# A change to a kernel

A Trainium2 kernel in Tile. Each change is traced through the code before it is run; then its result is given, and at the end why.

## The inputs

From the reference program:

~~~python
kernel_name = 'mk_recurrent_d1_jaxref_r4_987214'
_drawn_inputs = setup_inputs
def setup_inputs(seed: int=0):
    np.random.seed(seed)
    _w = jnp.asarray
    def _L0_attn_setup():
        import jax, jax.numpy as jnp
        import numpy as np
        import math
        FACTOR = 1
        key = jax.random.key(seed)
        x = jax.random.normal(key, (8, 128, 1024), dtype=jnp.float32)
        return {'x': x}
    _L0_attn_in = _L0_attn_setup()
    def _L0_ffn_setup():
        import jax, jax.numpy as jnp
        import numpy as np
        LORA_SCALING = 1.0 / 2.0
        def _qlora_linear(x, wq, A, B):
            w = jnp.tile(wq, (1, 4))
            base = x @ w.T
            lora = x @ A.T @ B.T
            return base + lora * LORA_SCALING
        key = jax.random.key(seed)
        ks = jax.random.split(key, 10)
        d, h, r = (1024, 2752, 2)
        return {'x': jax.random.normal(ks[0], (16, 1, d), dtype=jnp.float32), 'w1q': jax.random.normal(ks[1], (h, d // 4), dtype=jnp.float32) * 0.02, 'a1': jax.random.normal(ks[2], (r, d), dtype=jnp.float32) * 0.02, 'b1': jax.random.normal(ks[3], (h, r), dtype=jnp.float32) * 0.02, 'w3q': jax.random.normal(ks[4], (h, d // 4), dtype=jnp.float32) * 0.02, 'a3': jax.random.normal(ks[5], (r, d), dtype=jnp.float32) * 0.02, 'b3': jax.random.normal(ks[6], (h, r), dtype=jnp.float32) * 0.02, 'w2q': jax.random.normal(ks[7], (d, h // 4), dtype=jnp.float32) * 0.02, 'a2': jax.random.normal(ks[8], (r, h), dtype=jnp.float32) * 0.02, 'b2': jax.random.normal(ks[9], (d, r), dtype=jnp.float32) * 0.02}
    _L0_ffn_in = _L0_ffn_setup()
    _d = {'L0_attn_x': _L0_attn_in['x'], 'L0_ffn_w1q': _L0_ffn_in['w1q'], 'L0_ffn_a1': _L0_ffn_in['a1'], 'L0_ffn_b1': _L0_ffn_in['b1'], 'L0_ffn_w3q': _L0_ffn_in['w3q'], 'L0_ffn_a3': _L0_ffn_in['a3'], 'L0_ffn_b3': _L0_ffn_in['b3'], 'L0_ffn_w2q': _L0_ffn_in['w2q'], 'L0_ffn_a2': _L0_ffn_in['a2'], 'L0_ffn_b2': _L0_ffn_in['b2']}
    _x0 = _d['L0_attn_x']
    _d['L0_attn_x'] = jax.random.normal(jax.random.fold_in(jax.random.key(seed), 1), (2, 2048, 1024), dtype=_x0.dtype)
    del _x0
    return _d
def setup_inputs(seed=0):
    import zlib
    import numpy as np
    out = dict(_drawn_inputs(seed))
    spreads = {}
    factors = {'L0_ffn_a1': 8.0,
     'L0_ffn_b1': 8.0,
     'L0_ffn_a3': 8.0,
     'L0_ffn_b3': 8.0,
     'L0_ffn_a2': 8.0,
     'L0_ffn_b2': 8.0}
    for name, (base, spread) in spreads.items():
        noise = np.random.default_rng([zlib.crc32(name.encode()), seed]).standard_normal(out[name].shape)
        drawn = base * np.exp(spread * noise) if base else spread * noise
        out[name] = jnp.asarray(drawn.astype(out[name].dtype))
    for name, factor in factors.items():
        out[name] = (out[name] * factor).astype(out[name].dtype)
    return out
~~~

## The kernel

This version passes the check below.

~~~python
import math
from contextlib import ExitStack
import concourse.bass as bass
import concourse.tile as tile
from concourse import mybir
from concourse._compat import with_exitstack
from concourse.masks import make_identity
F32 = mybir.dt.float32
U32 = mybir.dt.uint32
I32 = mybir.dt.int32
AF = mybir.ActivationFunctionType
ALU = mybir.AluOpType
L = 1024
H = 2752
Q1 = L // 4
Q2 = H // 4
TOP = 6
EPS = 1e-5
P = 128
RT = 4
NR = RT * P
NC = 6
NL = 129
FULL = 5
REST = Q2 - FULL * P
HEAD = 32
TAIL = REST - HEAD
QF = FULL * P
MID = 2 * FULL
STEPS = MID + 1 + RT
ROLLS = 5
LEAD = 4
@with_exitstack
def block_kernel(ctx: ExitStack, tc: tile.TileContext, x, w13t, w0t, w5t, w2t, a13, b13, b5, a2t, tf, ti, pick, out):
    nc = tc.nc
    rows = x.shape[0]
    macros = rows // NR
    def pool(name, bufs, space=None):
        kw = {} if space is None else {"space": space}
        return ctx.enter_context(tc.tile_pool(name=name, bufs=bufs, **kw))
    const = pool("const", 1)
    p1 = pool("p1", 1)
    p2 = pool("p2", 2)
    p3 = pool("p3", 3)
    p5 = pool("p5", ROLLS)
    px = pool("px", 3)
    small = pool("small", 3)
    keep = pool("keep", 9)
    dram = pool("dram", 9, bass.MemoryType.DRAM)
    ps = pool("ps", 2, bass.MemoryType.PSUM)
    psf = pool("psf", 5, bass.MemoryType.PSUM)
    psu = pool("psu", 1, bass.MemoryType.PSUM)
    def bank(name):
        return ps.tile([P, 512], F32, tag="ps", name=name)
    def full(name):
        return psf.tile([P, 512], F32, tag="psf", name=name)
    ident = const.tile([P, P], F32)
    base = const.tile([P, 1], I32)
    basef = const.tile([P, 1], F32)
    mhalf = const.tile([P, 1], F32)
    euler = const.tile([P, 1], F32)
    tf_sb = const.tile([P, 8, P], F32)
    ti_sb = const.tile([P, 4, NL], F32)
    w13_sb = const.tile([P, FULL, 8, 2, P], F32)
    w5_sb = const.tile([P, 2, 3, P], F32)
    w2_sb = const.tile([P, NC, L], F32)
    t_sb = const.tile([P, 3, 2, 512], F32)
    b5_sb = const.tile([P, 3], F32)
    b13_sb = const.tile([P, FULL, 8], F32)
    a2_sb = const.tile([P, 288], F32)
    a13_sb = const.tile([P, 8, 32], F32)
    pick_sb = const.tile([P, P], F32)
    minus = const.tile([P, 1], F32)
    def constants():
        nc.gpsimd.memset(mhalf, -0.5)
        nc.scalar.activation(basef, mhalf, AF.Silu)
        nc.gpsimd.memset(euler, math.e)
        nc.gpsimd.memset(minus, -1.0)
        nc.gpsimd.memset(minus[0:1, :], 0.0)
        make_identity(nc, ident)
        nc.gpsimd.iota(base, pattern=[[0, 1]], base=0, channel_multiplier=2 * L)
    def with_zero(name, engine=nc.vector):
        b = p1.tile([P, 513], F32, tag="b", name=name)
        engine.memset(b[:, 512:513], 0.0)
        return b
    def fold_b(b, bcs):
        at = lambda first, par, n: bass.AP(b.tensor, b.offset + first, [list(b.ap[0]), [par, 2], [n, P]])
        nc.vector.tensor_tensor(bcs[:, 0:2, :], at(0, 1, 2), at(512, -1, -2), ALU.subtract)
        nc.vector.tensor_tensor(bcs[:, 2:4, :], at(2, -1, 2), at(510, 1, -2), ALU.add)
    def lessen(w, w0, engine):
        nc.vector.scalar_tensor_tensor(w(0), w0, minus, w(0), ALU.mult, ALU.add)
        engine.tensor_tensor(w(1), w(1), w0, ALU.subtract)
    def fold_a(a, yc, rest):
        half = lambda lo: a[:, lo : lo + 256].rearrange("p (n o) -> p o n", o=2)
        nc.vector.scalar_tensor_tensor(yc[:, 0:2, :], half(0), rest, half(256), ALU.subtract, ALU.add)
        nc.vector.tensor_tensor(yc[:, 2:4, :], half(0), half(256), ALU.subtract)
    def fold_lora(nat):
        pairs = px.tile([P, 2, 8, 4], F32, tag="x2", name="a_pairs")
        nc.gpsimd.tensor_tensor(pairs, nat[:, 0], nat[:, 1], ALU.add)
        nc.gpsimd.memset(a13_sb, 0.0)
        whole = px.tile([P, 8, 4], F32, tag="x2", name="a_whole")
        nc.gpsimd.tensor_tensor(whole[:, :2], pairs[:, 0, :2], pairs[:, 1, :2], ALU.add)
        nc.gpsimd.tensor_tensor(whole[:, 2:], pairs[:, 0, 2:], pairs[:, 1, 2:], ALU.subtract)
        nc.scalar.activation(a13_sb[:, :, :4], whole, AF.Copy, scale=0.125)
    B = lambda k, n: w2_sb[:, :4, :].rearrange("p (a k) l -> p a k l", k=2)[:, :, k, n * 512 : (n + 1) * 512]
    T1, T2, T3, T4 = B(0, 1), t_sb[:, 0], t_sb[:, 1], t_sb[:, 2]
    mix_weights = [
        lambda: nc.vector.tensor_tensor(T3, B(1, 1), B(0, 1), ALU.subtract),
        lambda: nc.vector.tensor_tensor(T1, B(0, 1), B(0, 0), ALU.subtract),
        lambda: nc.vector.tensor_tensor(T2, B(1, 1), T1, ALU.subtract),
        lambda: nc.vector.tensor_tensor(T4, B(1, 0), T2, ALU.subtract),
    ]
    class Corr:
        def __init__(self, m):
            self.m, self.x, self.scratch, self.parts, self.lag, self.w = m, {}, {}, {}, {}, None
        def load(self, r, pool=None, tag="x"):
            row = (self.m * RT + r) * P
            self.x[r] = (pool or p3).tile([P, L], F32, tag=tag, name=f"x_{self.m}_{r}")
            nc.sync.dma_start(self.x[r], x[row : row + P, :])
        def stats(self, r):
            n, xt = f"{self.m}_{r}", self.x[r]
            stats = small.tile([P, 2, 6], F32, tag="stats", name=f"stats_{n}")
            for h in range(2):
                nc.vector.bn_stats(stats[:, h, :], xt[:, h * 512 : (h + 1) * 512])
            mv = small.tile([P, 2], F32, tag="mv", name=f"mv_{n}")
            nc.vector.bn_aggr(mv, stats)
            var = small.tile([P, 1], F32, tag="var", name=f"var_{n}")
            nc.vector.tensor_scalar(var, mv[:, 1:2], EPS, None, ALU.add)
            rstd = small.tile([P, 1], F32, tag="rstd", name=f"rstd_{n}")
            nc.gpsimd.tensor_tensor(rstd, var, mhalf, ALU.pow)
            shift = small.tile([P, 1], F32, tag="shift", name=f"shift_{n}")
            nc.gpsimd.tensor_scalar(shift, mv[:, 0:1], rstd, -1.0, ALU.mult, ALU.mult)
            self.parts[r] = (shift, rstd)
        def norm(self, r, tags=("yc", "bcs")):
            n, xt = f"{self.m}_{r}", self.x[r]
            shift, rstd = self.parts[r]
            rest = small.tile([P, 1], F32, tag="rest", name=f"rest_{n}")
            nc.scalar.activation(xt, xt, AF.Identity, bias=shift, scale=rstd, accum_out=rest)
            nc.scalar.activation(rest, rest, AF.Copy, scale=1.0 / Q1)
            a = p1.tile([P, 512], F32, tag="a", name=f"a_{n}")
            b = with_zero(f"b_{n}")
            yc, bcs = [
                (px if tag == "x2" else p1).tile([P, 4, P], F32, tag=tag, name=f"{to}_{n}") for to, tag in zip(("yc", "bcs"), tags)
            ]
            nc.vector.tensor_tensor(a, xt[:, :512], xt[:, 512:], ALU.add)
            nc.vector.tensor_tensor(b[:, :512], xt[:, :512], xt[:, 512:], ALU.subtract)
            fold_a(a, yc, rest)
            fold_b(b[:, :], bcs)
            self.parts[r] = (yc, bcs)
        def save(self, r):
            scr = dram.tile([P, 2 * L], F32, tag="scr", name=f"scr_{self.m}_{r}")
            xt = self.x.pop(r)
            nc.sync.dma_start(scr[:, :L], xt)
            nc.sync.dma_start(scr[:, L:], xt)
            self.scratch[r] = scr
        def turn(self, r):
            m = self.m
            if r == 0:
                self.yT = p2.tile([P, 2, NR], F32, tag="yT", name=f"yT_{m}")
                self.cT = p1.tile([P, 2, NR], F32, tag="cT", name=f"cT_{m}")
                self.bT = p1.tile([P, 4, NR], F32, tag="bT", name=f"bT_{m}")
            cols = slice(r * P, (r + 1) * P)
            for i, src in enumerate(self.parts.pop(r)):
                t = bank(f"t{i}_{m}_{r}")
                for k in range(4):
                    nc.tensor.transpose(t[:, k * P : (k + 1) * P], src[:, k, :], ident)
                t3 = t.rearrange("p (k n) -> p k n", k=4)
                if i == 0:
                    nc.scalar.copy(self.yT[:, :, cols], t3[:, 0:2, :])
                    nc.scalar.copy(self.cT[:, :, cols], t3[:, 2:4, :])
                else:
                    nc.scalar.copy(self.bT[:, :, cols], t3)
        def lora_sum(self):
            acc = bank(f"ua_{self.m}")
            src = [self.yT[:, k, :] for k in range(2)] + [self.cT[:, k, :] for k in range(2)]
            src += [self.bT[:, k, :] for k in range(4)]
            for half in range(2):
                for g in range(4):
                    k = 4 * half + g
                    nc.tensor.matmul(
                        acc[32 * g : 32 * g + 32, :], lhsT=a13_sb[:, k, :], rhs=src[k], start=(half == 0), stop=(half == 1)
                    )
            self.some = p1.tile([P, NR], F32, tag="us", name=f"us_{self.m}")
            u = self.some[0:4, :]
            nc.scalar.copy(u, acc[0:4, :])
            for g in range(1, 4):
                nc.vector.tensor_tensor(u, acc[32 * g : 32 * g + 4, :], u, ALU.add)
        def lora_spread(self):
            rows = dram.tile([4, NR], F32, tag="rows", name=f"rows_{self.m}")
            nc.sync.dma_start(rows, self.some[0:4, :])
            self.second = p1.tile([P, 2, NR], F32, tag="second", name=f"second_{self.m}")
            for i in range(2):
                nc.sync.dma_start(
                    self.second[:, i, :], bass.AP(rows.tensor, rows.offset + (2 * i + 1) * NR, [[0, P], [1, NR]])
                )
            nc.sync.dma_start(self.yT[0:1, 0, :], rows[0:1, :])
            nc.sync.dma_start(self.yU[0:1, :], rows[2:3, :])
        def again(self, copy=nc.scalar.copy):
            self.yU = p1.tile([P, NR], F32, tag="yU", name=f"yU_{self.m}")
            copy(self.yU, self.yT[:, 0, :])
        def norm_first(self, r, b, yc):
            xt = self.x[r]
            shift, rstd = self.parts[r]
            rest = small.tile([P, 1], F32, tag="rest", name=f"rest_{self.m}_{r}")
            nc.scalar.activation(xt, xt, AF.Identity, bias=shift, scale=rstd, accum_out=rest)
            nc.scalar.activation(rest, rest, AF.Copy, scale=1.0 / Q1)
            a = p1.tile([P, 512], F32, tag="a", name=f"a_{self.m}_{r}")
            nc.vector.tensor_tensor(b[:, :512], xt[:, :512], xt[:, 512:], ALU.subtract)
            nc.vector.tensor_tensor(a, xt[:, :512], xt[:, 512:], ALU.add)
            fold_a(a, yc, rest)
            self.parts[r] = (b, yc)
        def back_first(self, r, back):
            b = self.parts[r][0]
            nc.scalar.copy(back, bass.AP(b.tensor, b.offset + 512, [list(b.ap[0]), [-1, 257]]))
            self.parts[r] += (back,)
        def turn_first(self, r, signs):
            m = self.m
            if r == 0:
                self.yT = p2.tile([P, 2, NR], F32, tag="yT", name=f"yT_{m}")
                self.cT = p1.tile([P, 2, NR], F32, tag="cT", name=f"cT_{m}")
                self.bT = p1.tile([P, 4, NR], F32, tag="bT", name=f"bT_{m}")
                self.some = p1.tile([P, NR], F32, tag="us", name=f"us_{m}")
            cols = slice(r * P, (r + 1) * P)
            b, yc, back = self.parts.pop(r)
            tb = full(f"t1_{m}_{r}")
            for k, (at, sign) in enumerate(((0, 1), (1, 1), (2, 0), (1, 0))):
                for h, (src, e) in enumerate(((b, ident), (back, signs[sign]))):
                    times = bass.AP(src.tensor, src.offset + at, [list(src.ap[0]), [2, P]])
                    nc.tensor.matmul(tb[:, k * P : (k + 1) * P], lhsT=times, rhs=e, start=(h == 0), stop=(h == 1))
            t = full(f"t0_{m}_{r}")
            for k in range(4):
                nc.tensor.transpose(t[:, k * P : (k + 1) * P], yc[:, k, :], ident)
            def copy_b():
                nc.scalar.copy(self.bT[:, :, cols], tb.rearrange("p (k n) -> p k n", k=4))
            def copy_y():
                t3 = t.rearrange("p (k n) -> p k n", k=4)
                nc.scalar.copy(self.yT[:, :, cols], t3[:, 0:2, :])
                nc.scalar.copy(self.cT[:, :, cols], t3[:, 2:4, :])
            return copy_b, copy_y
        def warm(self, count):
            t = full(f"warm_{self.m}")
            for k in range(count):
                nc.tensor.transpose(t[:, k % 4 * P : (k % 4 + 1) * P], ident, ident)
        def lora_sum_first(self, r, count):
            cols = slice(r * P, (r + count) * P)
            acc = bank(f"ua_{self.m}_{r}")
            src = [self.yT[:, k, cols] for k in range(2)] + [self.cT[:, k, cols] for k in range(2)]
            src += [self.bT[:, k, cols] for k in range(4)]
            for half in range(2):
                for g in range(4):
                    k = 4 * half + g
                    nc.tensor.matmul(
                        acc[32 * g : 32 * g + 32, : count * P], lhsT=a13_sb[:, k, :], rhs=src[k],
                        start=(half == 0), stop=(half == 1),
                    )
            return lambda: nc.scalar.copy(self.some[:, cols], acc[:, : count * P])
        def lora_first(self, ffn):
            m = self.m
            self.second = p1.tile([P, 2, NR], F32, tag="second", name=f"second_{m}")
            def on_all(i):
                acc = full(f"second_{m}_{i}")
                col = pick_sb[:, 2 * i + 1 : 2 * i + 2]
                every = bass.AP(col.tensor, col.offset, [list(col.ap[0]), [0, P]])
                nc.tensor.matmul(acc, lhsT=every, rhs=self.some, start=True, stop=True)
                return acc
            parts = []
            for g, spots in enumerate((((p2, "g"), (px, "x2")), ((p1, "zf2"), (p1, "zf3")))):
                e = full(f"fe_{m}_{g}")
                self.wave(e, g, 0)
                ec, e2 = [at.tile([P, NR], F32, tag=tag, name=f"{n}_{m}_{g}") for n, (at, tag) in zip(("ec", "e2"), spots)]
                nc.scalar.copy(ec, e)
                nc.scalar.activation(e2, e, AF.Square)
                parts.append((ec, e2))
            self.even_first = parts[1]
            gate = on_all(0)
            nc.vector.tensor_copy(self.second[:, 0, :], gate)
            acc = full(f"u_{m}")
            nc.tensor.matmul(acc, lhsT=pick_sb, rhs=self.some, start=True, stop=True)
            nc.vector.tensor_copy(self.yT[0:1, 0, :], acc[0:1, :])
            nc.vector.tensor_copy(self.yU[0:1, :], acc[32:33, :])
            o = full(f"fo_{m}_0")
            self.wave(o, 0, 1)
            up = on_all(1)
            ffn.seed(0, (0,))
            nc.scalar.copy(self.second[:, 1, :], up)
            ffn.seed(0, (1,))
            self.squares(0, *parts[0], o)
            ffn.seed(1)
        def wave(self, acc, g, par):
            if g < 2:
                for i, src in enumerate((self.yT, self.cT)):
                    at = slice(64 * i, 64 * i + 64)
                    nc.tensor.matmul(acc[at, :], lhsT=tf_sb[:, 2 * g + par, at], rhs=src[:, par, :], start=True, stop=True)
            else:
                src = self.bT[:, 2 * (g - 2) + par, :]
                nc.tensor.matmul(acc, lhsT=tf_sb[:, 2 * g + par, :], rhs=src, start=True, stop=True)
        def squares(self, g, ec, e2, o):
            m = self.m
            if g == 0:
                self.pwy = p1.tile([P, 2, NR], F32, tag="pwy", name=f"pwy_{m}")
            to = (self.pwy, self.cT, self.bT[:, 0:2, :], self.bT[:, 2:4, :])[g]
            where = (p1, "bcs") if m or g % 2 else (px, "x2")
            o2 = where[0].tile([P, NR], F32, tag=where[1], name=f"o2_{m}_{g}")
            nc.scalar.activation(o2, o, AF.Square)
            nc.vector.tensor_tensor(to[:, 1, :], ec, o, ALU.mult)
            nc.gpsimd.tensor_tensor(to[:, 0, :], e2, o2, ALU.add)
        def join(self, g):
            both, to = ((self.pwy, self.cT), (self.bT[:, 0:2, :], self.bT[:, 2:4, :]))[g // 2]
            nc.vector.tensor_tensor(both, both, to, ALU.add)
        def power(self, g):
            m = self.m
            e, o = bank(f"fe_{m}_{g}"), bank(f"fo_{m}_{g}")
            self.wave(e, g, 0)
            self.wave(o, g, 1)
            ec = p2.tile([P, NR], F32, tag="g", name=f"ec_{m}_{g}")
            e2 = px.tile([P, NR], F32, tag="x2", name=f"e2_{m}_{g}")
            nc.scalar.copy(ec, e)
            nc.scalar.activation(e2, e, AF.Square)
            self.squares(g, ec, e2, o)
        def odd_first(self):
            o = bank(f"fo_{self.m}_1")
            self.wave(o, 1, 1)
            self.squares(1, *self.even_first, o)
        def lags(self, r):
            n = f"{self.m}_{r}"
            cols = slice(r * P, (r + 1) * P)
            pw = [t[:, k, cols] for t in (self.pwy, self.bT) for k in range(2)]
            even, odd = bank(f"e_{n}"), bank(f"o_{n}")
            for acc, g in ((odd, 1), (even, 0)):
                for par in range(2):
                    k = 2 * g + 1 - par
                    nc.tensor.matmul(
                        acc[:, par * NL : (par + 1) * NL], lhsT=pw[k], rhs=ti_sb[:, k, :], start=True, stop=True
                    )
            oc = p1.tile([P, 2 * NL], F32, tag="oc", name=f"oc_{n}")
            nc.scalar.copy(oc, odd[:, : 2 * NL])
            corr = p1.tile([P, L], F32, tag="cT", name=f"corr_{n}")
            lag_at = lambda first, par, step, count: bass.AP(
                corr.tensor, corr.offset + first, [list(corr.ap[0]), [par, 2], [step, count]]
            )
            by_par = lambda t, count: t.rearrange("p (o n) -> p o n", o=2)[:, :, :count]
            nc.vector.tensor_tensor(
                lag_at(1, -1, 2, P), by_par(even[:, : 2 * NL], P), by_par(oc, P), ALU.add
            )
            nc.vector.tensor_tensor(
                lag_at(511, 1, -2, P), by_par(even[:, : 2 * NL], P), by_par(oc, P), ALU.subtract
            )
            nc.vector.tensor_tensor(corr[:, 256:257], even[:, 2 * NL - 1 : 2 * NL], oc[:, 2 * NL - 1 : 2 * NL], ALU.add)
            nc.scalar.copy(corr[:, 513:], bass.AP(corr.tensor, corr.offset + 511, [list(corr.ap[0]), [-1, 511]]))
            return corr
        def search(self, r, corr):
            n = f"{self.m}_{r}"
            if r == 0:
                self.top = small.tile([P, RT, 8], F32, tag="top", name=f"top_{self.m}")
            nc.vector.max(self.top[:, r, :], corr)
            where = small.tile([P, 8], U32, tag="where", name=f"where_{n}")
            nc.vector.max_index(where, self.top[:, r, :], corr)
            lag = keep.tile([P, 8], U32, tag="lag", name=f"lag_{n}")
            nc.vector.tensor_scalar(lag, where, float(L - 1), basef, ALU.min, ALU.add)
            self.lag[r] = lag
            if r == 0:
                self.e = small.tile([P, RT, TOP], F32, tag="e", name=f"e6_{self.m}")
            e = self.e[:, r, :]
            nc.vector.tensor_scalar(e, self.top[:, r, :TOP], self.top[:, r, 0:1], None, ALU.subtract)
            nc.gpsimd.tensor_tensor(e, bass.AP(euler.tensor, euler.offset, [list(euler.ap[0]), [0, TOP]]), e, ALU.pow)
        def weights(self, r=0, count=RT):
            m, e = self.m, self.e[:, r : r + count, :]
            if r == 0:
                self.w = small.tile([P, RT, TOP], F32, tag="w", name=f"w_{m}")
            total = small.tile([P, count], F32, tag="total", name=f"total_{m}_{r}")
            nc.vector.reduce_sum(total, e, mybir.AxisListType.X)
            nc.vector.reciprocal(total, total)
            each = bass.AP(total.tensor, total.offset, [list(total.ap[0]), [1, count], [0, TOP]])
            nc.vector.tensor_tensor(self.w[:, r : r + count, :], e, each, ALU.mult)
    class Gathers:
        def __init__(self):
            self.ready, self.flying, self.s = [], [], {}
        def add(self, st, r):
            self.ready += [(st, r, k) for k in range(TOP)]
        def begin(self):
            while self.ready and len(self.flying) < LEAD:
                st, r, k = self.ready.pop(0)
                g = p5.tile([P, L], F32, tag="roll", name=f"roll_{st.m}_{r}_{k}")
                nc.gpsimd.indirect_dma_start(
                    out=g, out_offset=None, in_=st.scratch[r].rearrange("p (n o) -> (p n) o", o=1),
                    in_offset=bass.IndirectOffsetOnAxis(ap=st.lag[r][:, k : k + 1], axis=0),
                )
                self.flying.append((st, r, k, g))
        def whole(self, m, r):
            assert self.last >= (m, r, TOP - 1)
            return self.s[m, r]
        def sum(self, count):
            for _ in range(count):
                if not self.flying:
                    self.begin()
                st, r, k, g = self.flying.pop(0)
                self.last = (st.m, r, k)
                w = st.w[:, r, k : k + 1]
                if k == 0:
                    s = self.s[st.m, r] = p3.tile([P, L], F32, tag="x" if r == RT - 1 else "s", name=f"s_{st.m}_{r}")
                    nc.scalar.activation(s, g, AF.Copy, scale=w)
                else:
                    s = self.s[st.m, r]
                    nc.vector.scalar_tensor_tensor(s, g, w, s, ALU.mult, ALU.add)
    class Ffn:
        def __init__(self, m, st):
            self.m, self.st = m, st
            self.zs, self.late, self.accs = {}, [], {}
        def start(self):
            self.zf = {}
            self.u2 = psu.tile([P, NR], F32, tag="u2", name=f"u2_{self.m}")
        def sum_of(self, c):
            self.zf[c] = p1.tile([P, NR], F32, tag=f"zf{c}", name=f"zf_{self.m}_{c}")
            return self.zf[c]
        def seed(self, i, which=(0, 1)):
            c, j = divmod(i, 4)
            if c == FULL and j < 3:
                acc = full(f"gu_{self.m}_{c}_{j}")
                for wi, at in ((0, slice(0, 64)), (1, slice(64, P))) if j == 2 else ((j, slice(0, P)),):
                    nc.scalar.activation(acc[at, :], self.st.second[at, wi, :], AF.Copy, scale=b5_sb[at, j : j + 1])
                self.accs[i] = acc
            if c >= FULL:
                return
            for wi in which:
                acc = full(f"gu_{self.m}_{c}_{j}_{wi}")
                q = 2 * j + wi
                nc.scalar.activation(acc, self.st.second[:, wi, :], AF.Copy, scale=b13_sb[:, c, q : q + 1])
                self.accs.setdefault(i, []).append(acc)
        def a2(self, c, zs):
            for j, z in enumerate(zs):
                n, at = (32, 32 * j) if c == 0 else (2, 4 * 32 + 8 * (c - 1) + 2 * j)
                nc.tensor.matmul(
                    self.u2[32 * j : 32 * j + n, :], lhsT=a2_sb[:, at : at + n], rhs=z,
                    start=(c == 0), stop=True, skip_group_check=True,
                )
        def a2_rest(self, zs):
            for z, at in zip(zs, (0, 64)):
                nc.tensor.matmul(
                    self.u2[at : at + 64, :], lhsT=a2_sb[:, 160 + at : 224 + at], rhs=z,
                    start=False, stop=True, skip_group_check=True,
                )
        def flush(self):
            while self.late:
                self.late.pop(0)()
        def up(self, c, pair, mid, half):
            zs, st = self.zs.setdefault(c, []), self.st
            for jj in range(2):
                j = 2 * pair + jj
                accs = self.accs.pop(4 * c + j)
                for wi, acc in enumerate(accs):
                    for k in range(2):
                        y = (st.yT[:, 0, :], st.yU)[wi] if k == 0 else st.yT[:, 1, :]
                        nc.tensor.matmul(
                            acc, lhsT=w13_sb[:, c, 2 * j + wi, k, :], rhs=y, start=False, stop=(k == 1),
                            skip_group_check=True,
                        )
                z = p5.tile([P, NR], F32, tag="z", name=f"z_{self.m}_{c}_{j}")
                nc.scalar.activation(z, accs[0], AF.Silu)
                self.seed(4 * c + j + 2)
                nc.vector.tensor_tensor(z, z, accs[1], ALU.mult)
                zs.append(z)
                if j == 1:
                    nc.gpsimd.tensor_tensor(self.sum_of(c), zs[0], zs[1], ALU.add)
                elif j > 1:
                    nc.gpsimd.tensor_tensor(self.zf[c], self.zf[c], z, ALU.add)
                if jj == 0:
                    self.flush()
                    mid()
                    half()
            if pair == 1:
                self.late.append(lambda: self.a2(c, zs))
        def up_rest(self, mid, half):
            st, c = self.st, FULL
            self.seed(4 * FULL + 2)
            gate, up, last = [self.accs.pop(4 * FULL + j) for j in range(3)]
            times = (st.yT[:, 0, :], st.yU)
            add = lambda acc, lhs, y: nc.tensor.matmul(
                acc, lhsT=lhs, rhs=y, start=False, stop=True, skip_group_check=True
            )
            head, tail = [p5.tile([P, NR], F32, tag="z", name=f"z_{self.m}_{c}_{j}") for j in range(2)]
            for wi, acc in enumerate((gate, up)):
                add(acc, w5_sb[:, 1, wi, :], st.yT[:, 1, :])
                add(acc, w5_sb[:, 0, wi, :], times[wi])
            nc.scalar.activation(head, gate, AF.Silu)
            nc.vector.tensor_tensor(head, head, up, ALU.mult)
            add(last, w5_sb[:, 1, 2, :], st.yT[:, 1, :])
            self.flush()
            for wi in range(2):
                at = slice(64 * wi, 64 * wi + 64)
                add(last[at, :], w5_sb[:, 0, 2, at], times[wi])
            nc.gpsimd.memset(tail[64:, :], 0.0)
            nc.scalar.activation(tail[:64, :], last[:64, :], AF.Silu)
            nc.vector.tensor_tensor(tail[:64, :], tail[:64, :], last[64:, :], ALU.mult)
            mid()
            half()
            self.late.append(lambda: self.a2_rest((head, tail)))
        def lora_mid(self):
            last = self.sum_of(FULL)
            nc.scalar.copy(last[64:, :], self.u2[64:, :])
            nc.vector.tensor_tensor(last[:64, :], self.u2[:64, :], last[64:, :], ALU.add)
            nc.scalar.copy(last[64:, :], last[:64, :])
        def mix(self, a):
            if a == 0:
                self.S = [
                    p1.tile([P, 4, P], F32, tag=tag, name=f"S{i}_{self.m}") for i, tag in ((1, "a"), (2, "yc"), (4, "b"))
                ]
            S1, S2, S4 = [t[:, 2 * a : 2 * a + 2, :] for t in self.S]
            A = lambda i, k: self.zf[2 * a + k].rearrange("p (q i n) -> p q i n", q=2, i=2)[:, :, i, :]
            nc.vector.tensor_tensor(S1, A(1, 0), A(1, 1), ALU.add)
            nc.vector.tensor_tensor(S2, S1, A(0, 0), ALU.subtract)
            nc.vector.tensor_tensor(A(1, 0), A(0, 0), A(1, 0), ALU.subtract)
            nc.vector.tensor_tensor(S4, A(0, 1), S2, ALU.subtract)
        def add_to(self, acc, forms, first=False):
            for a, (lhs, rhs) in enumerate(forms):
                nc.tensor.matmul(acc, lhsT=lhs, rhs=rhs, start=(first and a == 0), stop=True, skip_group_check=True)
        def plain(self, i, n):
            return [(self.zf[4][:, self.rc[i]], w2_sb[:, 4, n * 512 : (n + 1) * 512])]
        def rest(self, n, accs):
            for i, acc in enumerate(accs):
                at = slice(64 * i, 64 * i + 64)
                nc.tensor.matmul(
                    acc, lhsT=self.zf[FULL][at, self.rc[i]], rhs=w2_sb[at, FULL, n * 512 : (n + 1) * 512],
                    start=False, stop=True, skip_group_check=True,
                )
        def load_x(self, i, n):
            row = (self.m * RT + 2 * self.q + i) * P
            pool, tag = (p3, "x") if self.m == macros - 1 and (self.q, i, n) == (1, 1, 1) else (px, "x2")
            xt = self.xs[i, n] = pool.tile([P, 512], F32, tag=tag, name=f"x2_{self.m}_{2 * self.q + i}_{n}")
            nc.sync.dma_start(xt, x[row : row + P, n * 512 : (n + 1) * 512])
        def down_head(self, q, mid, half):
            self.q, self.xs = q, {}
            self.own = self.m == macros - 1 and q == 1
            for i, n in ((0, 0), (1, 0), (0, 1), (1, 1))[: 4 if self.own else 3]:
                self.load_x(i, n)
            self.rc = [slice((2 * q + i) * P, (2 * q + i + 1) * P) for i in range(2)]
            A = lambda i, k: [self.zf[2 * a + k][:, self.rc[i]] for a in range(2)]
            S = [[t[:, 2 * a + q, :] for a in range(2)] for t in self.S]
            both = lambda t: [t[:, a, :] for a in range(2)]
            self.forms = [
                list(zip(lhs, both(rhs)))
                for lhs, rhs in (
                    (A(0, 0), B(0, 0)), (A(0, 1), B(1, 0)), (S[2], B(1, 1)), (A(1, 1), T4), (S[0], T1), (S[1], T2), (A(1, 0), T3),
                )
            ]
            p1_, p2_, p3_, p4_, p5_, p6_, p7_ = self.forms
            self.ys = [full(f"y_{self.m}_{2 * q + i}_{n}") for n in range(2) for i in range(2)]
            y00, y10, y01, y11 = self.ys
            self.add_to(y01, p1_, True)
            nc.scalar.copy(y00, y01)
            self.add_to(y11, p7_, True)
            self.p7 = p5.tile([P, NR], F32, tag="z", name=f"p7_{self.m}_{q}")
            nc.scalar.copy(self.p7, y11)
            self.add_to(y01, p6_)
            nc.vector.tensor_tensor(y10, y01, self.p7, ALU.add)
            self.flush()
            mid()
            half()
            self.add_to(y00, p2_)
            self.add_to(y00, self.plain(0, 0))
        def down_tail(self, mid, half, s, between):
            p1_, p2_, p3_, p4_, p5_, p6_, p7_ = self.forms
            y00, y10, y01, y11 = self.ys
            self.add_to(y01, p5_)
            nc.vector.tensor_tensor(y11, y01, self.p7, ALU.add)
            mid()
            half()
            self.add_to(y10, p4_)
            self.add_to(y10, self.plain(1, 0))
            self.rest(0, (y00, y10))
            self.out(0, 0, y00, s)
            if not self.own:
                self.load_x(1, 1)
            self.out(1, 0, y10, s)
            between()
            self.add_to(y01, p3_)
            self.add_to(y01, self.plain(0, 1))
            self.add_to(y11, self.plain(1, 1))
            self.rest(1, (y01, y11))
            self.out(0, 1, y01, s)
            self.out(1, 1, y11, s)
        def out(self, i, n, acc, s):
            r = 2 * self.q + i
            row = (self.m * RT + r) * P
            last = self.m == macros - 1 and r >= 2 and n == 1
            cols = slice(n * 512, (n + 1) * 512)
            g = p2.tile([P, 512], F32, tag="g", name=f"g_{self.m}_{r}_{n}")
            xt = self.xs.pop((i, n))
            nc.scalar.activation(g, acc, AF.Silu)
            nc.vector.tensor_tensor(g, s(i)[:, cols], g, ALU.mult)
            (nc.vector if last else nc.gpsimd).tensor_tensor(xt, g, xt, ALU.add)
            nc.sync.dma_start(out[row : row + P, cols], xt)
    def plan(m, st, nxt, after, gathers, ffn_next):
        pre, mid, half, end = ([[] for _ in range(STEPS)] for _ in range(4))
        first = m == 0
        sums = [(0, 0), (1, 1), (1, 0)] + [(1, 1)] * 4 + [(2, 1)] * 3 + [(0, 0), (1, 0), (0, 0), (1, 2), (0, 0)]
        between = {MID + 2: [], MID + 4: []}
        if first:
            sums = [(0, 0)] * 5 + [(0, 1), (0, 1), (2, 1), (2, 2), (2, 1), (0, 2), (2, 1), (1, 1), (1, 2), (2, 0)]
            mid[0].extend([st.odd_first, mix_weights[0]])
            pre[1].extend([lambda: st.power(2), mix_weights[1]])
            mid[1].extend([mix_weights[2], lambda: st.power(3), mix_weights[3]])
            half[1].append(lambda: st.join(0))
            end[1].append(lambda: st.join(2))
            for r in range(RT):
                look(st, r, mid[2 + r], end[2 + r], gathers)
            for r in range(RT):
                half[3 + r].append(lambda r=r: st.weights(r, 1))
            for c in range(2, FULL + 1):
                pre[(0, 0, 1, 3)[c - 2]].append(lambda c=c: load_first(c))
                end[(2, 3, 5, 7)[c - 2]].append(lambda c=c: lessen_part(c))
        else:
            end[0].append(st.weights)
        if nxt is not None:
            if first:
                loads, norms, turns = (None, None, None, 3), (end[1], end[2], end[5], end[6]), (mid[6], pre[7], mid[7], pre[8])
                stats = (half[0], end[0], half[2], half[5])
                tags = (("yc", "bcs"), ("zf4", "zf5"), ("x2", "x2"), ("yc", "bcs"))
            else:
                loads, norms, turns = (None, None, 1, 3), (end[0], end[2], end[4], end[6]), (pre[2], pre[4], pre[6], pre[8])
                stats = (half[0], end[1], end[3], end[5])
                tags = (("yc", "bcs"),) * RT
            for r in range(RT):
                if loads[r] is not None:
                    pre[loads[r]].append(lambda r=r: nxt.load(r))
                stats[r].append(lambda r=r: nxt.stats(r))
                norms[r].append(lambda r=r: (nxt.norm(r, tags[r]), nxt.save(r)))
                turns[r].append(lambda r=r: nxt.turn(r))
            mid[8].append(nxt.lora_sum)
            pre[9].append(lambda: nxt.power(0))
            mid[9].append(lambda: nxt.power(2))
            pre[10].append(lambda: nxt.power(3))
            mid[10].append(lambda: nxt.power(1))
            end[10].extend([lambda: nxt.join(2), lambda: nxt.join(0)])
            end[MID + 1].extend([nxt.again, nxt.lora_spread])
            for r in range(RT):
                look(nxt, r, mid[MID + 1 + r], (mid[MID + 2], between[MID + 2], end[MID + 3], half[MID + 4])[r], gathers)
            mid[STEPS - 1].insert(0, lambda: ffn_next.seed(0, (0,)))
            between[MID + 4].append(lambda: (ffn_next.seed(0, (1,)), ffn_next.seed(1, (0,))))
            end[STEPS - 1].insert(0, lambda: ffn_next.seed(1, (1,)))
        for a in range(2):
            (half[9], pre[10])[a].append(lambda a=a: ffns[m].mix(a))
        end[MID + 1].append(ffns[m].lora_mid)
        if after is not None:
            pre[MID + 2].append(lambda: after.load(0))
            pre[MID + 4].append(lambda: after.load(1))
        return pre, mid, half, end, sums, between
    def look(st, r, at, then, gathers):
        box = []
        at.append(lambda: box.append(st.lags(r)))
        then.append(lambda: (st.search(r, box.pop()), gathers.add(st, r)))
    first_times = {}
    def load_first(c):
        w0 = first_times[c] = p3.tile([P, 8, P], F32, tag="s", name=f"w0_{c}")
        if c < FULL:
            nc.sync.dma_start(w0, bass.AP(w0t.tensor, w0t.offset + c * 8 * P, [[0, P], [P, 8], [1, P]]))
        else:
            nc.sync.dma_start(w0[:, :3, :], bass.AP(w0t.tensor, w0t.offset + c * 8 * P, [[0, P], [P, 3], [1, P]]))
    def lessen_part(c):
        w0 = first_times.pop(c)
        if c < FULL:
            lessen(lambda k: w13_sb[:, c, :, k, :], w0, nc.vector if c in (2, 3) else nc.gpsimd)
        else:
            lessen(lambda k: w5_sb[:, k, :, :], w0[:, :3, :], nc.gpsimd)
    with tc.manual_schedule():
        corrs = [Corr(m) for m in range(macros)] + [None, None]
        ffns = [Ffn(m, corrs[m]) for m in range(macros)] + [None]
        gathers = Gathers()
        st, then = corrs[:2]
        st.load(0)
        st.load(1)
        nat = p1.tile([P, 2, 2, 8, 4], F32, tag="pwy", name="a_nat")
        nc.sync.dma_start(nat, a13)
        st.load(2)
        st.load(3, p3, "s")
        nc.sync.dma_start(pick_sb, pick)
        nc.sync.dma_start(tf_sb, tf)
        nc.sync.dma_start(w13_sb[:, 0], w13t[:, 0])
        load_first(0)
        nc.sync.dma_start(b13_sb, b13)
        nc.sync.dma_start(w13_sb[:, 1], w13t[:, 1])
        load_first(1)
        nc.sync.dma_start(ti_sb, ti)
        nc.sync.dma_start(a2_sb, a2t)
        nc.sync.dma_start(b5_sb, b5)
        wide = p5.tile([P, L], F32, tag="roll", name="b_other")
        negative = p1.tile([P, P], F32, tag="zf1", name="negative")
        constants()
        nc.gpsimd.memset(wide[:, 512:513], 0.0)
        nc.gpsimd.tensor_scalar(negative, ident, -1.0, None, ALU.mult)
        bs = (with_zero("b_first", nc.gpsimd)[:, :], wide[:, :])
        ycs = [p1.tile([P, 4, P], F32, tag=tag, name=f"yc_{tag}") for tag in ("yc", "zf0")]
        backs = [p1.tile([P, 257], F32, tag=tag, name=f"back_{tag}") for tag in ("bcs", "zf2")]
        norm = lambda r: (st.norm_first(r, bs[r % 2], ycs[r % 2]), st.save(r))
        st.stats(0)
        st.stats(1)
        norm(0)
        back = lambda r: st.back_first(r, backs[r % 2][:, :])
        turn = lambda r: st.turn_first(r, (ident, negative))
        back(0)
        st.stats(2)
        norm(1)
        back(1)
        st.stats(3)
        copies_0 = turn(0)
        norm(2)
        for copy in copies_0:
            copy()
        copies = turn(1)
        st.warm(12)
        back(2)
        norm(3)
        for copy in copies:
            copy()
        fold_lora(nat)
        copies = turn(2)
        back(3)
        for copy in copies:
            copy()
        copies = turn(3)
        copy_sum = st.lora_sum_first(0, 3)
        for copy in copies:
            copy()
        copy_sum()
        st.lora_sum_first(3, 1)()
        nc.vector.tensor_copy(basef, base)
        st.again(nc.gpsimd.tensor_copy)
        lessen_part(0)
        lessen_part(1)
        then.load(0)
        then.load(1)
        nc.sync.dma_start(w2_sb[:, :4], w2t[:, :4])
        nc.sync.dma_start(w13_sb[:, 2], w13t[:, 2])
        then.load(2)
        for c in range(3, FULL):
            nc.sync.dma_start(w13_sb[:, c], w13t[:, c])
        nc.sync.dma_start(w5_sb, w5t)
        nc.sync.dma_start(w2_sb[:, 4:], w2t[:, 4:])
        st.lora_first(ffns[0])
        nc.scalar.activation(a2_sb, a2_sb, AF.Copy, scale=0.5)
        for m in range(macros):
            ffn = ffns[m]
            ffn.start()
            pre, mid, half, end, sums, between = plan(m, corrs[m], corrs[m + 1], corrs[m + 2], gathers, ffns[m + 1])
            for p in range(STEPS):
                for f in pre[p]:
                    f()
                gathers.begin()
                middle = lambda p=p: [f() for f in mid[p]]
                def others(p=p):
                    gathers.sum(sums[p][0])
                    if sums[p][0]:
                        gathers.begin()
                    for f in half[p]:
                        f()
                if p < MID:
                    ffn.up(p // 2, p % 2, middle, others)
                elif p == MID:
                    ffn.up_rest(middle, others)
                else:
                    q, part = divmod(p - MID - 1, 2)
                    if part == 0:
                        ffn.down_head(q, middle, others)
                    else:
                        s = lambda i, q=q: gathers.whole(m, 2 * q + i)
                        ffn.down_tail(middle, others, s, lambda p=p: [f() for f in between[p]])
                gathers.sum(sums[p][1])
                for f in end[p]:
                    f()
def _tables():
    import numpy as np
    def wave(f, t):
        return np.exp(-2j * np.pi * (np.outer(t, f) % L) / L)
    n, k = np.arange(P), np.arange(64)
    blocks = [np.zeros((P, P)) for _ in range(4)]
    for par in range(2):
        w = np.concatenate([wave(4 * k, 2 * n + par), wave(4 * k + 2, 2 * n + par)], 1)
        last = wave([256], 2 * n + par)[:, 0]
        blocks[par][:], blocks[2 + par][:] = w.real, w.imag
        blocks[par][:, 0], blocks[2 + par][:, 0] = (last.real, last.imag)[par], 0.0
    odd = 2 * n + 1
    blocks += [wave(odd, 2 * n + par).real for par in range(2)]
    last = wave(odd, 2 * n + 2).imag
    last[-1] *= 0.5
    blocks += [last, wave(odd, 2 * n + 1).imag]
    evens = np.concatenate([[256], 4 * k[1:], 4 * k + 2])
    once = evens == 256
    back = []
    for f, even, cross in ((evens, np.where(once, 2.0, 4.0), np.where(once, 0.0, 8.0)), (odd, 4.0, 8.0)):
        for lags, scale in ((2 * np.arange(NL), even), (2 * np.arange(NL) + 1, cross)):
            back.append((scale / L * wave(f, lags).real).T)
    return np.stack(blocks, 1).astype(np.float32), np.ascontiguousarray(np.stack(back, 1).astype(np.float32))
def kernel(**inputs):
    import numpy as np
    import concourse.bacc as bacc
    from concourse.bass_utils import run_bass_kernel_spmd
    f32 = np.float32
    v = {k[3:] if k == "L0_attn_x" else k[7:]: np.asarray(a) for k, a in inputs.items()}
    xin = np.ascontiguousarray(inputs["L0_attn_x"])
    w13 = np.stack([v[k].reshape(4, Q2, P, 2)[:, :QF].reshape(4, FULL, P, P, 2) for k in ("w1q", "w3q")])
    w13 = np.ascontiguousarray(w13.transpose(4, 2, 1, 0, 5, 3)).reshape(P, FULL, 8, 2, P)
    w0 = np.zeros((FULL + 1, 8, P), f32)
    w0[:FULL] = w13[0, :, :, 0]
    b = np.stack([v[k].reshape(4, Q2, 2)[:, :QF].reshape(4, FULL, P, 2) for k in ("b1", "b3")])
    b = b.transpose(4, 2, 1, 0, 3).reshape(2, FULL, 8, P)
    w13[0, :, :, 0] = b[0]
    b13 = np.ascontiguousarray(b[1].transpose(2, 0, 1))
    w5 = np.zeros((P, 2, 3, P), f32)
    b5 = np.zeros((2, 3, P), f32)
    for wi, (wn, bn) in enumerate((("w1q", "b1"), ("w3q", "b3"))):
        w = v[wn].reshape(4, Q2, P, 2)[:, QF:].transpose(2, 3, 0, 1)
        b = v[bn].reshape(4, Q2, 2)[:, QF:].transpose(2, 0, 1)
        w5[:, :, wi] = w[..., :HEAD].reshape(P, 2, P)
        w5[:, :, 2, 64 * wi : 64 * wi + 64] = w[..., HEAD:].reshape(P, 2, 64)
        b5[:, wi] = b[..., :HEAD].reshape(2, P)
        b5[:, 2, 64 * wi : 64 * wi + 64] = b[..., HEAD:].reshape(2, 64)
    w0[FULL, :3] = w5[0, 0]
    w5[0, 0] = b5[0]
    b5 = np.ascontiguousarray(b5[1].T)
    w2t = np.zeros((P, NC, L), f32)
    w2t[:, :FULL] = v["w2q"].T[:QF].reshape(FULL, P, L).transpose(1, 0, 2)
    for to in (0, 64):
        for at in (0, 32):
            w2t[to + at : to + at + 2, FULL] = v["b2"].T
        w2t[to + 2 : to + 32, FULL] = v["w2q"].T[QF : QF + 30]
        w2t[to + 34 : to + 52, FULL] = v["w2q"].T[QF + 30 :]
    a13 = np.zeros((P, 4, 8, 4), f32)
    both = np.concatenate([v["a1"], v["a3"]]).T
    n = np.arange(P)
    for par in range(2):
        k, at = 2 * n + par, (2 * n + 2, 2 * n + 1)[par]
        for part in (par, 2 + par):
            for i, t in enumerate((k, k + 256, k + 512, k + 768)):
                a13[:, 2 * (i % 2) + i // 2, part] = both[t]
        for i, t in enumerate((k, k + 512, -k, 512 - k)):
            a13[:, 2 * (i % 2) + i // 2, 4 + par] = both[t % L]
        for i, t in enumerate((at, at + 512, 512 - at, -at)):
            a13[:, 2 * (i % 2) + i // 2, 6 + par] = both[t % L]
    a13[-1, [1, 3], 6] = 0
    a13 = a13.reshape(P, 2, 2, 8, 4).transpose(0, 2, 1, 3, 4).copy()
    pick = np.zeros((P, P), f32)
    a2t = np.zeros((P, 288), f32)
    for i in range(4):
        at, own = 32 * i, 2 * (i == 1)
        for g in range(4):
            pick[32 * g + np.arange(4), at + (np.arange(4) ^ own)] = 1.0
    a2 = v["a2"].T.reshape(4, Q2, 2)
    for j in range(4):
        a2t[:, 32 * j : 32 * j + 2] = a2[j, :P]
        for c in range(1, FULL):
            at = 4 * 32 + 8 * (c - 1) + 2 * j
            a2t[:, at : at + 2] = a2[j, c * P : (c + 1) * P]
        for i in range(REST):
            first = i < HEAD
            row = HEAD * j + i if first else TAIL * j + i - HEAD
            at = 160 if first else 224
            a2t[row, at : at + 2] = a2[j, QF + i]
            a2t[row, at + (2 + i if i < 30 else 4 + i)] = 2.0
    tf, ti = _tables()
    arrays = {
        "x": xin.reshape(-1, L), "w13t": w13, "w0t": w0, "w5t": w5, "w2t": w2t,
        "a13": a13, "b13": b13, "b5": b5, "a2t": a2t, "tf": tf, "ti": ti, "pick": pick,
    }
    nc = bacc.Bacc("TRN2", target_bir_lowering=False, num_devices=1)
    args = [nc.dram_tensor(f"in_{k}", a.shape, F32, kind="ExternalInput").ap() for k, a in arrays.items()]
    args.append(nc.dram_tensor("out_0", arrays["x"].shape, F32, kind="ExternalOutput").ap())
    with tile.TileContext(nc) as tc:
        block_kernel(tc, *args)
    r = run_bass_kernel_spmd(nc, [{f"in_{k}": a for k, a in arrays.items()}], core_ids=[0])
    return r.results[0]["out_0"].reshape(xin.shape)
~~~

## The check

Each version is built for the chip and then run in the instruction-level simulator with its race detector on. The run must end, and the outputs must be finite and agree with the reference within bounds. A version can fail by a data race, a semaphore race, a deadlock, NaN or inf, wrong values, a read of memory that it has not written, or a refusal by the build. The simulator fills memory that was never written with NaN and refuses most reads of bytes that still belong to an earlier tile. Tile gives a tile its slot at its first write; tiles of one tag take their slots in the order in which the code first writes them, while other ready work may be reordered; a deadlock over slots is found when the kernel is built.

## Change 1, to the kernel above

~~~diff
--- before.py
+++ after.py
@@ -625,13 +625,14 @@
                 stats[r].append(lambda r=r: nxt.stats(r))
                 norms[r].append(lambda r=r: (nxt.norm(r, tags[r]), nxt.save(r)))
                 turns[r].append(lambda r=r: nxt.turn(r))
-            mid[8].append(nxt.lora_sum)
-            pre[9].append(lambda: nxt.power(0))
+            mid[8].append(lambda: nxt.power(0))
+            between[MID + 2].append(nxt.lora_sum)
             mid[9].append(lambda: nxt.power(2))
             pre[10].append(lambda: nxt.power(3))
             mid[10].append(lambda: nxt.power(1))
             end[10].extend([lambda: nxt.join(2), lambda: nxt.join(0)])
-            end[MID + 1].extend([nxt.again, nxt.lora_spread])
+            end[MID + 1].append(nxt.again)
+            between[MID + 2].append(nxt.lora_spread)
             for r in range(RT):
                 look(nxt, r, mid[MID + 1 + r], (mid[MID + 2], between[MID + 2], end[MID + 3], half[MID + 4])[r], gathers)
             mid[STEPS - 1].insert(0, lambda: ffn_next.seed(0, (0,)))
~~~

### Trace

1. The diff has one hunk in `plan`, under `if nxt is not None`.
- `nxt.power(0)` moves from `pre[9]` to `mid[8]`. It touches PSUM tag "ps", tags "g", "x2", "bcs", "pwy", and reads `yT`, `cT`.
- `nxt.lora_sum` moves from `mid[8]` to `between[MID + 2]`. It touches tag "ps", tag "us", and reads `yT`, `cT`, `bT`.
- `nxt.again` stays in `end[MID + 1]`.
- `nxt.lora_spread` moves from `end[MID + 1]` to `between[MID + 2]`. It touches DRAM tag "rows", tag "second", `yT[0:1, 0, :]` and `yU[0:1, :]`.

2. Constants: FULL = 5, MID = 10, STEPS = 10 + 1 + 4 = 15, and macros = 4096 / 512 = 8. Steps 0..9 run `up`, step 10 `up_rest`, 11 `down_head` (q=0), 12 `down_tail` (q=0), 13 and 14 the same for q=1. `between[12]` is a key of `between` and is called inside `down_tail` at p = 12. Its list becomes `lora_sum`, `lora_spread`, then the search of r = 1 from `look`.

3. Are the inputs of `power(0)` written by `mid[8]`? The last turn sits in `pre[8]` for both first and later macros, so `yT`, `cT`, `bT` hold all four column blocks. `wave(e, 0, 0)` and `wave(o, 0, 1)` read `yT[:, par, :]` and `cT[:, par, :]`. `squares(0)` writes only the new `pwy` and its scratch tile `o2`, not `yT` or `cT`. The previous `pwy` was last read by `lags(3)`: `mid[14]` of the earlier macro, or `mid[5]` for m = 0. That slot is free.

4. Do the tags that `power(0)` takes still have slots? Tag "bcs" (`o2`, since nxt.m ≥ 1) was last held by the parts consumed in `turn(3)` at `pre[8]`. For m = 0 the "x2" pair from `norm(2)` is consumed in `turn(2)` at `mid[7]`, and "x2" has 3 slots. Tag "g" has 2 slots and `out` does not begin before step 12. The two "ps" banks are released by `squares` in the same call. No cycle arises.

5. What do `cT` and `bT` hold when `lora_sum` now runs? Its sources are `src = [self.yT[:, k, :] ...] + [self.cT[:, k, :] ...]` and `src += [self.bT[:, k, :] for k in range(4)]`. In `squares`, `to = (self.pwy, self.cT, self.bT[:, 0:2, :], self.bT[:, 2:4, :])[g]`. So `power(2)` in `mid[9]` overwrites `bT[:, 0:2]`, `power(3)` in `pre[10]` overwrites `bT[:, 2:4]`, and `power(1)` in `mid[10]` overwrites `cT`. `join(2)` in `end[10]` adds again into `bT[:, 0:2]`. At step 12 six of the eight sources (k = 2..7) hold power spectra instead of folded inputs. The LoRA sums for macros 1..7 would be wrong if the kernel ran.

6. Is the `cT` slot still held by `cT_{m+1}` at step 12? `lags` allocates `corr = p1.tile([P, L], F32, tag="cT", ...)`, and `p1` has one slot per tag. In the passing code the last reader of `cT` is `join(0)` in `end[10]`, so `corr_{m+1}_0` takes the slot in `mid[11]`. Tile releases a tile after all its accessors. After the change the matmuls k = 2, 3 of `lora_sum` at step 12 are accessors of `cT`. The first write of `corr_{m+1}_0`, `nc.vector.tensor_tensor(lag_at(1, -1, 2, P), ...)` at `mid[11]`, must therefore wait for those matmuls.

7. Can those matmuls run ahead? The code is under `tc.manual_schedule()`, whose reordering rules are not printed. The data and slot dependencies decide it anyway. `lora_sum` needs `acc = bank(f"ua_{m}")`, tag "ps", 2 slots. `lags(0)` takes both slots as `even, odd = bank(...), bank(...)`. `odd` is freed by `nc.scalar.copy(oc, odd...)`, while `even` is read by the blocked writes of `corr_0`. Next in tag order come `o_1` and `e_1` from `lags(1)` at `mid[12]`, written before `ua`. `o_1` takes the one free slot. Its copy into `oc` (tag "oc", one slot) needs the release of `oc_0`, which is read by the blocked `corr_0` writes. Both banks stay held, and `e_1` and then `ua` never get one.

8. The cycle is: `corr_0` write → release of `cT` → `lora_sum` matmuls → "ps" slot → release of `e_0` or `o_1` → `corr_0` write. It arises already for m = 0, nxt = macro 1, on any order of the other work.

9. Remaining places. `again` at `end[11]` copies `yT[:, 0, :]` before `lora_spread` overwrites row 0 of both tiles, as before. `self.some[0:4]` is written by `lora_sum` just ahead of its read. `second` is written at step 12, before `ffn_next.seed(0, (0,))` in `mid[14]`. No tile or operand form is new.

10. Two faults were found. The wrong LoRA values of step 5 need a run. The slot cycle of steps 6 to 8 is certain and is found when the kernel is built, so it comes first. The forecast is a deadlock over the "cT" and "ps" slots.

Verdict before the run: it deadlocks (chance of passing: 2 in 100).

### Result

The version deadlocked.

~~~text
DeadlockException: Deadlock detected!
Tile corr_1_0_1196 (needed by I-1197, InstTensorTensor from kernel.py::342) is waiting for a slot of tag 'cT' of pool 'p1' (bufs=1); all of that tag's slots are held by cT_1_850.
Tile e_1_1_1239 (needed by I-1243, InstMatmult from kernel.py::332) is waiting for a slot of tag 'ps' of pool 'ps' (bufs=2); all of that tag's slots are held by e_1_0_1188, o_1_1_1240.
Tile roll_0_3_1_1207 (needed by I-1210, InstDMACopy from kernel.py::384) is waiting for a slot of tag 'roll' of pool 'p5' (bufs=5); all of that tag's slots are held by roll_0_2_2_1076, roll_0_2_3_1114, roll_0_2_4_1158, roll_0_2_5_1162, roll_0_3_0_1203.
If the tiles on a line above must be live at the same time, raise bufs= for their tag or give some of them another tag.
  line 867, in kernel: with tile.TileContext(nc) as tc:
~~~

## Trying a fix

Steps 6 to 8 found it: corr_1_0_1196 lacks tag 'cT' (bufs=1), held by cT_1_850, and e_1_1_1239 lacks 'ps', held by e_1_0_1188 and o_1_1_1240. The repair must also cure step 5, so nxt.lora_sum belongs before nxt.power(2).

~~~diff
--- before.py
+++ after.py
@@ -627,5 +627,5 @@
                 turns[r].append(lambda r=r: nxt.turn(r))
             mid[8].append(lambda: nxt.power(0))
-            between[MID + 2].append(nxt.lora_sum)
+            pre[9].append(nxt.lora_sum)
             mid[9].append(lambda: nxt.power(2))
             pre[10].append(lambda: nxt.power(3))
~~~

At pre[9] the sums read cT and bT untouched, since power(0) writes neither of them; cT is then released after join(0), before corr takes its slot, and the ps bank is freed by the copies in lora_sum. The early power(0) and the late lora_spread stay. The new load is the us tile kept until step 12, alone in its slot, and second and row 0 of yT and yU are still written before their next readers at step 14. Little risk remains. Chance of passing: 94 in 100.

The patched version passed the check.

The pass confirms `nxt.lora_sum` at `pre[9]`, after `power(0)` and before `power(2)`, with no second fault; the patched version was not run on a chip. It cures the fault and gives up the move of the sums to step 12; `power(0)` at `mid[8]` and the late `lora_spread` stay. The forecast's "their next readers at step 14" holds for `second` alone: row 0 of `yT` and `yU` is next read by `up` in the next macro. The "ps" bank in `lora_sum` is freed by one copy and three adds, the last of them an add, and not by copies alone.

## Why change 1 failed

The rule comes from the code: `corr = p1.tile([P, L], F32, tag="cT", ...)` shares a one-slot tag with `self.cT`, and the slot returns only after the last reader of `cT`. Before the change `join(0)` in `end[10]` was that reader, one step ahead of `lags(0)`. After it, the reader was `lora_sum`, which needs a "ps" bank behind `e_1`, and the banks were held by work that waits for the first write of `corr`; that closes the cycle. The second fault has its own rule: a read must come before the `squares` writes over the same tile, and `mid[8]` kept `lora_sum` ahead of them.

On a chip. The build stops while the instructions are being ordered, so no program exists and nothing reaches a chip.

The trace in hindsight. The forecast was right, and steps 6 to 8 decided it. Step 6 found the new last reader of `cT`, and step 7 named the two holders of "ps" that the message prints. One detail of step 4 is false: `squares` reads only the bank `o`, while `e` is last read by the copy and the `Square` in `power` itself; both banks are still freed within the call, so the step's conclusion stands. Step 7 argued from slots alone, and the message agrees, since `cT_1_850` still holds its slot. The "oc" link is not in the message and stays likely. The wrong values of step 5 were never seen in a run, and the patched version removes their source as well.

To carry over. When a reader of a tile moves later in a schedule, find the later tile of the same tag whose first write needs that slot; with one slot it is the next one. If the moved read now comes after that write in the code, check whether the read waits for the write through data, slots or queue order. If it does, the kernel deadlocks. Check too whether the tile is overwritten in place between the old and the new position.
